# A change to a kernel

A Trainium2 kernel in raw Bass. Each change is traced through the code before it is run; then its result is given, and at the end why.

## The inputs

The reference program's inputs, by name, type and shape:

~~~text
L0_attn_x: float32 [2, 1024, 128]
L0_attn_Wq: float32 [4, 128, 128]
L0_attn_bq: float32 [4, 128]
L0_attn_Wk: float32 [4, 128, 128]
L0_attn_bk: float32 [4, 128]
L0_attn_Wv: float32 [4, 128, 128]
L0_attn_bv: float32 [4, 128]
L0_attn_Wo: float32 [4, 128, 128]
L0_attn_bo: float32 [4, 128]
L0_attn_u_bias: float32 [4, 16, 8]
L0_attn_W1: float32 [4, 512, 128]
L0_attn_b1: float32 [4, 512]
L0_attn_W2: float32 [4, 128, 512]
L0_attn_b2: float32 [4, 128]
L0_attn_ln1_w: float32 [4, 128]
L0_attn_ln1_b: float32 [4, 128]
L0_attn_ln2_w: float32 [4, 128]
L0_attn_ln2_b: float32 [4, 128]
L0_ffn_W: float32 [128, 128]
L0_ffn_b: float32 [128]
L0_ffn_lora_down: float32 [4, 100]
L0_ffn_lora_up: float32 [50, 4]
L0_ffn_down_aux: float32 [100, 128]
L0_ffn_up_aux: float32 [128, 50]
L1_attn_wq: float32 [16, 64, 128]
L1_attn_wk: float32 [16, 64, 128]
L1_attn_wv: float32 [16, 64, 128]
L1_attn_wo: float32 [128, 1024]
L1_ffn_gate_w: float32 [8, 128]
L1_ffn_wg: float32 [8, 128, 176]
L1_ffn_wu: float32 [8, 128, 176]
L1_ffn_wd: float32 [8, 176, 128]
L1_ffn_swg: float32 [128, 352]
L1_ffn_swu: float32 [128, 352]
L1_ffn_swd: float32 [352, 128]
~~~

## The kernel

This version passes the check below. Parts that the changes do not touch are left out, as marked.

~~~python
from contextlib import ExitStack
import numpy as np
import concourse.bass as bass
from concourse import mybir
F32 = mybir.dt.float32
BF16 = mybir.dt.bfloat16
ALU = mybir.AluOpType
ACT = mybir.ActivationFunctionType
AX_X = mybir.AxisListType.X
P = 128
NB, S, D = 2, 1024, 128
T = NB * S
NT = T // P
CH = 512
# ... lines 15 to 20 stand in the diff
NF = FF // P
TERMS = [(0, 0), (0, 1), (0, 2), (1, 0), (1, 1), (2, 0)]
HALF = len(TERMS) * HD0
KROWS = 2 * HALF
KMAX = KROWS + 2
SB_ = S // P
# ... lines 27 to 35 left out
WQ, WQS, WK, WV, WO = range(5)
VC = ["bq", "bqs", "u", "us", "bk", "ln1w", "ln1b", "ln2w", "ln2b", "b1_0", "b1_1", "b1_2", "b1_3"]
COL = {n: i for i, n in enumerate(VC)}
NVC = len(VC)
VB = {"bv": 0, "bo": 1, "b2": 2}
SB_ = S // P
# ... lines 42 to 51 left out
NA = len(A_LIST)
# ... lines 53 to 63 left out
    return out
V_LN, V_PROJ, V_A = NC, 3 * NC, NA + 1
V_GROUP = V_A + S // CH
# ... lines 67 to 72 stand in the diff
A_LAYER = A_K + NG * A_B + A_G
USES = [len(range(u, NG, 3)) for u in range(3)]
STEPS1 = [[(b, ib) for b in range(NB)] for ib in range(TPC)] + [[(b, ib)] for b in range(NB) for ib in range(TPC, SB_)]
# ... lines 76 to 110 left out
def place(first, last, kind, u, which):
    own, before = vec_only(pair_items(first, last)), vec_only(pair_items(False, False))
# ... lines 113 to 115 left out
V_R = V_START + LAYERS * V_LAYER
# ... lines 117 to 127 left out
PV0 = 3 + LAYERS * NG * NS
CX0 = 2 + LAYERS * NG * (S // CH)
assert V_PAIR % 2 == 0 and NS1 % BUF1 == 0 and P_SLOT + V1_PROJ <= NS1 and M_SLOT < SLOTS
assert len(group_items(False)) == V_GROUP and V_LAYER % 2 == 0 and A_LAYER % 2 == 0
def at(items, kind, which):
    return [i for i, (_, k, w) in enumerate(items) if (k, w) == (kind, which)][0]
def m_item(g):
# ... lines 135 to 140 stand in the diff
def up_at(j):
    return max(2 * j - 1, 0)
def build(nc, x_d, wa_d, w1_d, w2_d, vc_d, vb_d, wt_d, fb_d, ld_d, da_d, lu_d, ua_d, rot_d, pos_d,
          qkv1_d, wo1_d, gate_d, moe_d, out_d):
    q_scr = nc.dram_tensor("q_scr", [NB, H0, KROWS, S], BF16, kind="Internal").ap()
    k_scr = nc.dram_tensor("k_scr", [NB, H0, HALF, S], BF16, kind="Internal").ap()
    p_scr = nc.dram_tensor("p_scr", [3, HD0, S], BF16, kind="Internal").ap()
    with ExitStack() as ctx:
        def sb(name, shape, dt=F32):
            return ctx.enter_context(nc.sbuf_tensor(name, shape, dt))
        def sem(name):
            return ctx.enter_context(nc.semaphore(name))
        vecb = [ctx.enter_context(nc.psum_tensor(f"vecb{i}", [P, CH], F32)) for i in range(2)]
        actb = [ctx.enter_context(nc.psum_tensor(f"actb{i}", [P, 2, CH], F32)) for i in range(2)]
        ctxb = ctx.enter_context(nc.psum_tensor("ctxb", [P, 2, CH], F32))
        h = sb("h", [P, NT, D])
        res = sb("res", [P, NT, D])
        xn = sb("xn", [P, NT, D])
        xnT = sb("xnT", [P, T])
        vtok = sb("vtok", [P, NT, D])
        att = sb("att", [P, NT, D])
# ... lines 162 to 168 left out
        wa = sb("wa", [P, 5, D])
        w1 = sb("w1", [P, FF])
        w2 = sb("w2", [P, NF, D])
        vc = sb("vc", [P, NVC])
        vb = sb("vb", [P, 3, D])
        bu = sb("bu", [P, 2])
        ident = sb("ident", [P, P])
# ... lines 176 to 178 left out
        half = sb("half", [P, NT])
        stats = sb("stats", [P, NT, 6])
        mv = sb("mv", [P, NT, 2])
        vare = sb("vare", [P, NT])
        rstd = sb("rstd", [P, NT])
# ... lines 184 to 196 left out
        rtmp, kf = hid[:, 2, :], hid[:, 3, :]
# ... lines 198 to 202 left out
        parts = {"k": kp[:, :, :], "q": pparts[:, 0], "r": pparts[:, 1]}
        whole = {"k": kf, "q": qf, "r": rf}
# ... lines 205 to 211 left out
        wr = kst[:, :, :, :].rearrange("p u h t -> p (u h t)").bitcast(F32)[:, 0:14 * NT * NE]\
            .rearrange("p (k t e) -> p k t e", k=14, t=NT)
        names = {}
        def s(name):
            if name not in names:
                names[name] = sem(name)
            return names[name]
# ... lines 219 to 224 stand in the diff
        UNITS = [(b, w) for b in range(NB) for w in ("k", "q", "r")]
        NU, NW = len(UNITS), len(UNITS) // NB
        SCR = 3 * len(TERMS)
        def split(eng, l, b):
            col = slice(b * S, (b + 1) * S)
            for n in range(NW + 1):
                if n < NW:
                    w = UNITS[n][1]
                    eng.wait_ge(s("part1"), l * NU + b * NW + n + 1)
                    eng.tensor_tensor(whole[w][:, col], whole[w][:, col], parts[w][:, 0, col],
                                      ALU.subtract).then_inc(s(f"remainder{b}"), 1)
                if n:
                    w = UNITS[n - 1][1]
                    eng.wait_ge(s("part2"), l * NU + b * NW + n)
# ... lines 239 to 242 left out
        def _(sp):
            def load(dst, src, name):
                sp.dma_start(dst, src).then_inc(s(name), 16)
            tok = "(t p) d -> p t d"
# ... lines 247 to 252 stand in the diff
            load(lws[0:LORA_U, LORA_R + LORA_U:], ua_d, "lora_in")
            load(lw[0:LORA_D, 0, :], da_d, "lora_in")
            load(w2[:, 0, :], wt_d, "lora_in")
            load(vb[:, 0, :], fb_d.partition_broadcast(P), "lora_in")
            sp.wait_ge(s("pos_part3"), 1)
            load(p_scr.rearrange("k d t -> d k t"), kp[0:HD0, :, 0:S], "pos_out")
            sp.wait_ge(s("pos_out"), 16)
            for t, (_, kpart) in enumerate(TERMS):
                for u in range(3):
                    for r in range(GH):
                        load(kst[t * HD0:(t + 1) * HD0, u, r, :], p_scr[kpart], "pos_in")
            def stack_load(g):
                u, (b, hg) = g % 3, divmod(g, GPB)
# ... lines 266 to 276 stand in the diff
                        sp.wait_ge(s("scr_out0"), 16 * SCR * (l + 1))
                        for g in range(2):
                            stack_load(g)
                        sp.wait_ge(s("vec_read"), vec_read(V_START + l * V_LAYER + V_LN + 2 * NC - 1))
                        stack_load(2)
                    for part in range(3):
                        if part < 2:
                            sp.wait_ge(s(("part1", "part2")[part]), l * NU + n + 1)
                        else:
                            sp.wait_ge(s(f"part3_{b}"), l * NW + n % NW + 1)
# ... lines 287 to 291 left out
                for g in range(NG):
                    sp.wait_ge(s("vec_read"), vec_read(V_START + l * V_LAYER + m_item(g)))
                    for k in range(2):
                        load(qst[KROWS + k:KROWS + k + 1, g % 3].rearrange("p h (i t) -> p (h i) t", t=P),
                             nm[:, k, :], "maxrow_in")
                    if 1 <= g and g + 2 < NG:
                        sp.wait_ge(s("act_full"), l * A_LAYER + A_K + g * A_B)
# ... lines 299 to 304 stand in the diff
                load(mw[:, u, :], moe_d[u], f"moe_in{u}")
            with sp.Fori(1, MOE_TURNS) as i:
                for u in range(2):
                    sp.wait_ge(s("vec_full"), V_MOE + (i - 1) * MOE_V + down_at((u + 1) * NC - 1) + 1)
                    load(mw[:, u, :], moe_d[i * 2 + u], f"moe_in{u}")
            def head_weights(hd, par):
                load(w1[:, par * 3 * HD1:(par + 1) * 3 * HD1], qkv1_d[hd], f"head_in{par}")
            def pair_weights(j, base, first, last):
                for u in range(2):
                    if not last:
                        sp.wait_ge(s("vec_full"), V_P0 if first and not u else
                                   base + place(first, last, "P", u - 1, V1_PROJ - 1) + 1)
                        head_weights(2 * j + u + 2, u)
                    if not u:
                        if not first:
                            sp.wait_ge(s("vec_full"), base + place(first, last, "Y", -1, HALVES + 1) + 1)
# ... lines 321 to 327 left out
            sp.wait_ge(s("vec_read"), vec_read(V_P1 + (H1 // 2 - 2) * V_PAIR + len(vec_only(pair_items(False, True))) - 1))
            load(out_d.rearrange(tok, p=P), res[:, :, :], "out_done")
            sp.wait_ge(s("out_done"), 16)
        @block.gpsimd
        def _(pool):
            pool.memset(ident[:, :], 0.0).then_inc(s("pool_zero"), 1)
            pool.memset(amask[:, :], 0.0).then_inc(s("pool_zero"), 1)
            pool.memset(vst[:, :, :, :, :], 0.0).then_inc(s("pool_zero"), 1)
            pool.memset(half[:, :], -0.5).then_inc(s("half_set"), 1)
# ... lines 337 to 341 left out
            pool.affine_select(out=bmask[:, :], in_=bmask[:, :], compare_op=ALU.is_ge, fill=NEG, base=0,
                               pattern=[[1, P]], channel_multiplier=-1).then_inc(s("ident_set"), 1)
            pool.affine_select(out=ident[:, :], in_=ident[:, :], compare_op=ALU.not_equal, fill=1.0, base=0,
                               pattern=[[-1, P]], channel_multiplier=1).then_inc(s("ident_set"), 1)
            pool.affine_select(out=amask[:, CH - P:CH], in_=amask[:, CH - P:CH], compare_op=ALU.is_ge, fill=NEG,
                               base=0, pattern=[[-1, P]], channel_multiplier=1).then_inc(s("amask_set"), 1)
# ... lines 348 to 360 stand in the diff
            pool.wait_ge(s("pos_part2"), 1)
# ... lines 362 to 368 stand in the diff
                    row = vb[:, which:which + 1, :].to_broadcast([P, NT, D])
                    pool.tensor_tensor(h[:, :, :], h[:, :, :], row, ALU.add).then_inc(s("bias_added"), 1)
                def stage_v(g):
# ... lines 372 to 374 left out
                    src = vtok[:, b * SB_:(b + 1) * SB_, hg * GH * HD0:(hg + 1) * GH * HD0]
                    pool.tensor_copy(vst[:, g % 2, :, :, 0:HD0],
                                     src.rearrange("p t (h d) -> p t h d", h=GH)).then_inc(s("vst_ready"), 1)
# ... lines 378 to 390 stand in the diff
                    pool.wait_ge(s("act_full"), A_MOE + i * MOE_J - (1 - u) * NC)
                    alone(pool, "pool_seen")
                    pool.tensor_copy(ownb[:, u, :], mw[0:KFULL, u, 3 * P:4 * P]).then_inc(s("owner_ready"), 1)
        @block.scalar
        def _(act):
            act.sem_inc(s("act_read"), 2)
            act.sem_inc(s("ctx_read"), 2)
            act.wait_ge(s("pos_in"), 16)
            act.activation(kp[0:HD0, 0, 0:S], kf[0:HD0, 0:S], ACT.Copy).then_inc(s("pos_part1"), 1)
            act.wait_ge(s("pos_remainder"), 1)
            act.activation(kp[0:HD0, 1, 0:S], kf[0:HD0, 0:S], ACT.Copy).then_inc(s("pos_part2"), 1)
            act.wait_ge(s("pos_out"), 16)
# ... lines 403 to 427 stand in the diff
                        act.wait_ge(s("prob_read"), 3 + (l * NG + g) * NS + C_END[c] + 1)
                        if g:
                            act.wait_ge(s("vec_full"), vbase + t_item(g - 1, c) + 1)
                        act.activation(osb[:, c, :], ctxb[:, c, :], ACT.Copy).then_inc(s("ctx_read"), 1)
                    for st, (c, jb, i0, w) in enumerate(STEPS):
                        act.wait_ge(s("prob_read"), (l * NG + g) * NS + st + 1)
                        for pr in range(GH // 2):
                            k = A_K + g * A_B + st * (GH // 2) + pr
                            act.wait_ge(s("act_full"), base + k + 1)
                            act.activation(prob[:, (g * NS + st) % 3, 2 * pr:2 * pr + 2, 0:w],
                                           actb[k % 2][:, :, 0:w], ACT.Exp, scale=SCALE0).then_inc(s("act_read"), 1)
# ... lines 439 to 441 left out
                for n in range(A_G):
                    cp, m = divmod(n, NF)
                    k = A_K + NG * A_B + n
                    act.wait_ge(s("act_full"), base + k + 1)
                    act.activation(hid[:, m, cp * 2 * CH:(cp + 1) * 2 * CH],
                                   actb[k % 2][:, :, :].rearrange("p a t -> p (a t)"), ACT.Gelu,
                                   bias=vc[:, COL["b1_0"] + m:COL["b1_0"] + m + 1]).then_inc(s("act_read"), 1)
            act.wait_ge(s("route"), 3)
            act.activation(wr[:, 1], wr[:, 1], ACT.Exp).then_inc(s("route_exp"), 1)
            with act.Fori(0, MOE_TURNS) as i:
                for j in range(MOE_J):
                    act.wait_ge(s("act_full"), A_MOE + i * MOE_J + j + 1)
                    act.activation(moeb[:, 0, j % 2, :], actb[j % 2][:, 0, :], ACT.Silu).then_inc(s("silu"), 1)
                    act.activation(moeb[:, 1, j % 2, :], actb[j % 2][:, 1, :], ACT.Copy).then_inc(s("act_read"), 1)
            def pair_exp(j, base, first, last):
                for kind, u, n in pair_items(first, last):
# ... lines 458 to 461 left out
                    if n >= BUF1 or u or not first:
                        un, m = u - (n < BUF1), (n - BUF1) % NS1
                        x = -(-len(blocks1(m)) // TPC) - 1
                        act.wait_ge(s("vec_full"), base + place(first, last, "T", un, (m, x)) + 1)
                    if u or not first:
                        act.wait_ge(s("vec_read"), vec_read(base + place(first, last, "V", u - 1, n)))
                    src, dst = pairs[n % BUF1][:, :, :].rearrange("p u t -> p (u t)"), prob1[:, n % BUF1, :]
                    for i, (b, ib) in enumerate(STEPS1[n]):
                        col = slice(i * CH, i * CH + (ib + 1) * P)
                        ins = act.activation(dst[:, col], src[:, col], ACT.Exp, bias=nmax[:, n, i:i + 1],
                                             accum_out=zsum[:, n, i:i + 1])
                    ins.then_inc(s("act_read"), 1)
# ... lines 474 to 478 left out
        def _(pe):
            pe.sem_inc(s("prob_read"), 3)
            pe.wait_ge(s("ident_set"), 3)
            def vec_bank(idx, par):
# ... lines 483 to 489 stand in the diff
                mm.then_inc(s("vec_full"), 1)
            def add_mask(scores):
                return pe.matmul(scores, identb[:, :], bmask[:, :], start=False, stop=True)
# ... lines 493 to 497 left out
            pe.matmul(bank[0:LORA_R, 0:D], lws[0:LORA_D, 0:LORA_R], lw[0:LORA_D, 0, :], start=True,
                      stop=True).then_inc(s("vec_full"), 1)
            bank = vec_bank(k + 1, k + 1)
            pe.wait_ge(s("vec_read"), vec_read(k))
            pe.matmul(bank[0:LORA_U, 0:D], lws[0:LORA_R, LORA_R:LORA_R + LORA_U], lw[0:LORA_R, 1, :], start=True,
                      stop=True).then_inc(s("vec_full"), 1)
            bank = vec_bank(k + 2, k + 2)
            pe.wait_ge(s("vec_read"), vec_read(k + 1))
            pe.matmul(bank[:, 0:D], lw[0:LORA_U, 2, :], lws[0:LORA_U, LORA_R + LORA_U:], start=True,
                      stop=True).then_inc(s("vec_full"), 1)
            pe.wait_ge(s("vec_read"), vec_read(k + 2))
            for c in range(NC):
# ... lines 510 to 515 left out
                mm.then_inc(s("vec_full"), 1)
            pe.wait_ge(s("pos_in"), 16 * POS_DMAS)
            pe.wait_ge(s("ones_set"), 2)
            with pe.Fori(0, LAYERS) as l:
                vbase = V_START + l * V_LAYER
                abase = l * A_LAYER
                def vbank(k):
                    return vec_bank(vbase + k, V_START + k)
                def dense(k, w, c):
# ... lines 525 to 545 stand in the diff
                        t = c * TPC + j
                        mm = pe.matmul(bank[:, j * P:(j + 1) * P], xnT[:, t * P:(t + 1) * P], wa[:, WV, :],
                                       start=True, stop=True)
                    mm.then_inc(s("vec_full"), 1)
                def pass_a(g, k, i):
# ... lines 551 to 554 left out
                    pe.matmul(bank[:, 0:w], qst[0:KROWS, g % 3, r, ib * P:(ib + 1) * P],
                              kst[0:KROWS, g % 3, r, k0:k0 + w], start=True, stop=True).then_inc(s("vec_full"), 1)
                def maxima(g, k):
                    bank = vbank(k)
                    pe.wait_ge(s("max_ready"), l * NG + g + 1)
                    pe.transpose(bank[0:GH * SB_, 0:P], mxa[:, :, :].rearrange("p h i -> p (h i)"),
                                 ident[:, :]).then_inc(s("vec_full"), 1)
                def pass_b(g, st, pr):
# ... lines 563 to 565 left out
                    if True:
                        k = A_K + g * A_B + st * (GH // 2) + pr
                        pe.wait_ge(s("act_read"), abase + k + 1)
# ... lines 569 to 574 left out
                        mm.then_inc(s("act_full"), 1)
                def pv(g, st):
# ... lines 577 to 581 left out
                    pe.wait_ge(s("act_read"), act_read(abase + A_K + g * A_B + 2 * st + 1))
# ... lines 583 to 586 left out
                def turn(g, k, c):
# ... lines 588 to 591 left out
                    mm.then_inc(s("vec_full"), 1)
# ... lines 593 to 595 left out
                for g in range(NG):
                    items = group_items(g == NG - 1)
                    for slot in range(SLOTS):
# ... lines 599 to 614 left out
                        if not last_turn:
                            vec_item(2)
                        if slot >= LAG:
# ... lines 618 to 644 stand in the diff
                        pe.wait_ge(s("act_read"), abase + k + 1)
                        for x in range(2):
                            c = 2 * cp + x
                            mm = pe.matmul(actb[k % 2][:, x, :], w1[:, m * P:(m + 1) * P],
                                           xnT[:, c * CH:(c + 1) * CH], start=True, stop=True)
# ... lines 650 to 655 stand in the diff
                        for m in range(NF):
                            mm = pe.matmul(bank[:, j * P:(j + 1) * P], hid[:, m, t * P:(t + 1) * P], w2[:, m, :],
# ... lines 658 to 664 stand in the diff
            for t in range(NT):
                mm = pe.matmul(bank[:, t * NE:(t + 1) * NE], xnT[:, t * P:(t + 1) * P], vc[:, 0:NE],
                               start=True, stop=True)
            mm.then_inc(s("vec_full"), 1)
            pe.wait_ge(s("route"), N_ROUTE)
            for c in range(NC):
                idx = V_R + NC + 1 + c
# ... lines 672 to 675 left out
                mm.then_inc(s("vec_full"), 1)
            pe.wait_ge(s("vec_read"), vec_read(V_MOE - 1))
            with pe.Fori(0, MOE_TURNS) as i:
                def down(j):
# ... lines 680 to 686 left out
                    mm.then_inc(s("vec_full"), 1)
                for j in range(MOE_J):
# ... lines 689 to 692 left out
                    pe.wait_ge(s("act_read"), A_MOE + i * MOE_J + j + 1)
# ... lines 694 to 696 left out
                    pe.matmul(actb[j % 2][:, 1, :], ownb[:, u, :], wT[:, c * CH:(c + 1) * CH],
                              start=True, stop=True).then_inc(s("act_full"), 1)
                    k = up_at(j)
                    bank = vec_bank(V_MOE + i * MOE_V + k, V_MOE + k)
                    pe.matmul(bank[:, :], mw[:, u, P:2 * P], tokens, start=True, stop=True)\
                        .then_inc(s("vec_full"), 1)
# ... lines 703 to 735 left out
            def pair(j, base, pbase, first, last):
                v = 0
                for kind, u, x in pair_items(first, last):
# ... lines 739 to 748 left out
                    if kind == "T":
                        n, part = x
                        pe.wait_ge(s("act_read"), act_read(A_H + (2 * j + u) * NS1 + n))
                        for i, (_, _, col) in enumerate(blocks1(n)[part * TPC:(part + 1) * TPC]):
                            mm = pe.transpose(bank[:, i * P:(i + 1) * P], prob1[:, n % BUF1, col:col + P], ident[:, :])
                        mm.then_inc(s("vec_full"), 1)
                    if kind == "V":
                        m = -(-len(blocks1(x)) // TPC) - 1
                        pe.wait_ge(s("vec_read"), vec_read(base + place(first, last, "T", u, (x, m))))
# ... lines 758 to 762 left out
                        mm.then_inc(s("vec_full"), 1)
                    if kind == "X":
                        n = [n for n in range(NS1) for b, ib in STEPS1[n] if (b * SB_ + ib) // TPC == x][-1]
                        pe.wait_ge(s("vec_read"), vec_read(base + place(first, last, "V", u, n)))
                        for i in range(TPC):
                            mm = pe.transpose(bank[:, i * P:(i + 1) * P], att[:, x * TPC + i, :], ident[:, :])
                        mm.then_inc(s("vec_full"), 1)
                    if kind == "Y":
                        pe.wait_ge(s("vec_read"), vec_read(base + place(first, last, "X", u, x)))
# ... lines 772 to 776 left out
                        mm.then_inc(s("vec_full"), 1)
# ... lines 778 to 783 left out
        def _(dve):
            dve.sem_inc(s("vec_read"), 2)
            dve.memset(kst[KROWS:KMAX, :, :, :].rearrange("p u h t -> p (u h t)"), 1.0).then_inc(s("ones_set"), 1)
            def full(idx):
# ... lines 788 to 808 stand in the diff
            k = NC
            full(k)
            dve.tensor_copy(lw[0:LORA_R, 1, :], vecb[k % 2][0:LORA_R, 0:D]).then_inc(s("vec_read"), 1)
            full(k + 1)
            dve.tensor_copy(lw[0:LORA_U, 2, :], vecb[(k + 1) % 2][0:LORA_U, 0:D]).then_inc(s("vec_read"), 1)
            full(k + 2)
            dve.wait_ge(s("lora_in"), 96)
            dve.tensor_tensor(lw[:, 0, :], vecb[k % 2][:, 0:D], w2[:, 0, :], ALU.add).then_inc(s("vec_read"), 1)
            dve.wait_ge(s("res_in"), 16)
            dve.tensor_tensor(res[:, :, :], res[:, :, :], vb[:, 0:1, :].to_broadcast([P, NT, D]),
                              ALU.add).then_inc(s("res_bias"), 1)
            dve.wait_ge(s("res_bias"), 1)
            for c in range(NC):
# ... lines 822 to 824 left out
                dve.tensor_tensor(part, vecb[idx % 2][:, :].rearrange("p (t d) -> p t d", t=TPC), part,
                                  ALU.add).then_inc(s("vec_read"), 1)
# ... lines 827 to 834 left out
            with dve.Fori(0, LAYERS) as l:
                vbase = V_START + l * V_LAYER
                def bank_of(k):
                    return vecb[(V_START + k) % 2]
                def affine(k, c, w, b):
                    full(vbase + k)
# ... lines 841 to 856 stand in the diff
                    dve.tensor_scalar(qf[:, col], bank_of(k)[:, :], vc[:, COL["bq"]:COL["bq"] + 1], None, ALU.add)
                    dve.scalar_tensor_tensor(out=rf[:, col], in0=bank_of(k)[:, :], scalar=bu[:, 0:1],
                                             in1=rot[:, 0, pos], op0=ALU.add, op1=ALU.mult)\
                        .then_inc(s("vec_read"), 1)
                    full(vbase + k + 1)
                    dve.scalar_tensor_tensor(out=rtmp[:, col], in0=bank_of(k + 1)[:, :], scalar=bu[:, 1:2],
                                             in1=rot[:, 1, pos], op0=ALU.add, op1=ALU.mult)\
                        .then_inc(s("rot_half"), 1)
                    dve.wait_ge(s("rot_half"), l * NC + c + 1)
                    dve.tensor_tensor(rf[:, col], rf[:, col], rtmp[:, col], ALU.add).then_inc(s("vec_read"), 1)
                    if c == S // CH - 1:
                        split(dve, l, 0)
                for c in range(NC):
                    k = V_LN + 2 * NC + c
                    full(vbase + k)
                    dve.tensor_tensor(vtok[:, c * TPC:(c + 1) * TPC, :],
                                      bank_of(k)[:, :].rearrange("p (t d) -> p t d", t=TPC),
                                      vb[:, VB["bv"]:VB["bv"] + 1, :].to_broadcast([P, TPC, D]),
                                      ALU.add).then_inc(s("vec_read"), 1)
                def maximum(k, i):
# ... lines 877 to 879 left out
                    row_max(bank_of(k), out, w, diagonal, False).then_inc(s("vec_read"), 1)
# ... lines 881 to 909 left out
                for g in range(NG):
                    for k, (_, kind, x) in enumerate(group_items(g == NG - 1)):
                        k += V_G0 + g * V_GROUP
                        if kind == "A":
                            maximum(k, x)
                        if kind == "M":
                            combine(g + 1, k)
# ... lines 917 to 945 stand in the diff
            n_route = [0]
            def route(ins):
                n_route[0] += 1
                ins.then_inc(s("route"), 1)
                dve.wait_ge(s("route"), n_route[0])
            idx = V_R + NC
# ... lines 952 to 998 left out
                dve.tensor_copy(wT[:, c * CH:(c + 1) * CH], vecb[idx % 2][0:KFULL, :]).then_inc(s("vec_read"), 1)
# ... lines 1000 to 1016 left out
                    dve.tensor_tensor(hb, hb, moeb[:, 1, j % 2, :], ALU.mult).then_inc(s("vec_read"), 1)
# ... lines 1018 to 1022 left out
            def project(idx, par_v, par, n):
                full(idx)
                bank = vecb[par_v % 2]
                if n < NC:
                    col = slice(n * CH, (n + 1) * CH)
                    dve.tensor_scalar(hid[0:HD1, 2 * par, col], bank[0:HD1, :], SCALE1, None, ALU.mult)
                    dve.tensor_copy(hid[0:HD1, 2 * par + 1, col], bank[HD1:2 * HD1, :]).then_inc(s("vec_read"), 1)
# ... lines 1030 to 1036 left out
            def pair(j, base, pbase, first, last):
                v = 0
                for kind, u, x in pair_items(first, last):
                    par = u % 2
                    if kind == "S":
# ... lines 1042 to 1044 left out
                        src = pairs[x % BUF1]
                        src = src[:, :, 0:w] if len(STEPS1[x]) > 1 else src[:, :, :].rearrange("p u t -> p (u t)")[:, 0:w]
# ... lines 1047 to 1070 left out
                        dve.tensor_copy(osb[:, X_BUF[x], :], bank[:, :]).then_inc(s("vec_read"), 1)
# ... lines 1072 to 1154 left out
~~~

## The check

Each version is built for the chip and then run in the instruction-level simulator with its race detector on. The run must end, and the outputs must be finite and agree with the reference within bounds. A version can fail by a data race, a semaphore race, a deadlock, NaN or inf, wrong values, a read of memory that it has not written, or a refusal by the build. The simulator fills memory that was never written with NaN and refuses most reads of bytes that still belong to an earlier tile.

## Change 1, to the kernel above

~~~diff
--- before.py
+++ after.py
@@ -15,6 +15,7 @@
 NC = T // CH
 TPC = CH // P
 LAYERS, H0, HD0, FF = 4, 16, 8, 512
+NTB, CB = NT // NB, NC // NB
 GH = 4
 NG = NB * H0 // GH
 GPB = NG // NB
@@ -67,6 +68,10 @@
 V_ATT = V_A + (NG - 1) * V_GROUP + S // CH
 V_LAYER = V_LN + V_PROJ + V_ATT + 4 * NC
 V_START = 2 * NC + 3
+LN_AT = [b * 3 * CB + x for b in range(NB) for x in range(CB)]
+Q_AT = [b * 3 * CB + CB + 2 * x for b in range(NB) for x in range(CB)]
+X_AT = [b * 2 * CB + x for b in range(NB) for x in range(CB)]
+O_AT = [b * 2 * CB + CB + x for b in range(NB) for x in range(CB)]
 V_G0 = V_LN + V_PROJ + V_A
 V_POST = V_LN + V_PROJ + V_ATT
 A_K, A_B, A_G = NC // 2, NS * GH // 2, 2 * NF
@@ -135,6 +140,7 @@
     return V_G0 - 1 if g == 0 else V_G0 + (g - 1) * V_GROUP + at(group_items(False), "M", 0)
 def t_item(g, c):
     return V_G0 + g * V_GROUP + at(group_items(g == NG - 1), "T", c)
+LN_LAST = "last"
 N_ROUTE = 31
 def down_at(j):
     return 2 * j + 2 if j < MOE_J - 1 else 2 * MOE_J - 1
@@ -219,6 +225,8 @@
         def vec_read(idx):
             return idx + 3
         act_read = vec_read
+        def ln_count(n, b):
+            return NB * 2 * LAYERS + 3 + b if n is LN_LAST else NB * n + b
         def alone(eng, name):
             eng.sem_inc(s(name), 1)
         block = ctx.enter_context(nc.Block())
@@ -247,6 +255,8 @@
             load(h[:, :, :], x_d.rearrange(tok, p=P), "x_in")
             load(res[:, :, :], x_d.rearrange(tok, p=P), "res_in")
             load(kf[0:HD0, 0:S], pos_d, "pos_in")
+            for dst, src in ((vc[:, :], vc_d), (wa[:, :, :], wa_d), (w1[:, :], w1_d)):
+                load(dst, src[0], "weights_in")
             load(rot[:, :, :], rot_d, "rot_in")
             load(lws[0:LORA_D, 0:LORA_R], ld_d, "lora_in")
             load(lws[0:LORA_R, LORA_R:LORA_R + LORA_U], lu_d, "lora_in")
@@ -266,11 +276,20 @@
                 hs = slice(hg * GH, (hg + 1) * GH)
                 load(qst[0:KROWS, u], q_scr[b, hs].rearrange("h r t -> r h t"), f"stack_in{u}")
                 load(kst[HALF:KROWS, u], k_scr[b, hs].rearrange("h r t -> r h t"), f"stack_in{u}")
-            with sp.Fori(0, LAYERS) as l:
-                sp.wait_ge(s("vec_read"), V_START + 2 + l * V_LAYER)
-                for dst, src in ((vc[:, :], vc_d), (wa[:, :, :], wa_d), (vb[:, :, :], vb_d), (w1[:, :], w1_d),
-                                 (w2[:, :, :], w2_d)):
-                    load(dst, src[l], "weights_in")
+            sp.wait_ge(s("vec_read"), V_START + 2)
+            load(vb[:, :, :], vb_d[0], "weights_in")
+            load(w2[:, :, :], w2_d[0], "w2_in")
+            def next_weights(l):
+                sp.wait_ge(s("vec_full"), V_START + l * V_LAYER + V_POST + O_AT[-1] + 1)
+                load(wa[:, :, :], wa_d[l + 1], "weights_in")
+                sp.wait_ge(s("bias_added"), 2 * l + 2)
+                load(vb[:, :, :], vb_d[l + 1], "weights_in")
+                sp.wait_ge(s("act_read"), act_read((l + 1) * A_LAYER - 1))
+                load(vc[:, :], vc_d[l + 1], "weights_in")
+                load(w1[:, :], w1_d[l + 1], "weights_in")
+                sp.wait_ge(s("vec_full"), V_START + (l + 1) * V_LAYER)
+                load(w2[:, :, :], w2_d[l + 1], "w2_in")
+            def layer(l, last):
                 for n, (b, w) in enumerate(UNITS):
                     col = slice(b * S, (b + 1) * S)
                     if n == NW:
@@ -299,6 +318,11 @@
                         if g + 2 == GPB:
                             sp.wait_ge(s("scr_out1"), 16 * SCR * (l + 1))
                         stack_load(g + 2)
+                if not last:
+                    next_weights(l)
+            with sp.Fori(0, LAYERS - 1) as l:
+                layer(l, False)
+            layer(LAYERS - 1, True)
             sp.wait_ge(s("vec_read"), vec_read(V_R - 1))
             load(vc[:, 0:NE], gate_d, "gate_in")
             for u in range(2):
@@ -348,13 +372,17 @@
             pool.memset(vst[:, :, :, :, HD0:HD0 + 1].rearrange("p u a h o -> p (u a h) o"), 1.0)\
                 .then_inc(s("ones_set"), 1)
             pool.wait_ge(s("half_set"), 1)
-            def ln_rstd(n, eps):
-                pool.wait_ge(s("ln_aggr"), NT * (n + 1))
+            def ln_rstd(n, b, eps):
+                k, tiles = ln_count(n, b), slice(b * NTB, (b + 1) * NTB)
+                pool.wait_ge(s("ln_aggr"), NTB * (k + 1))
                 alone(pool, "pool_seen")
-                pool.tensor_scalar(vare[:, :], mv[:, :, 1], eps, None, ALU.add).then_inc(s("ln_eps"), 1)
-                pool.wait_ge(s("ln_eps"), n + 1)
-                pool.tensor_tensor(rstd[:, :], vare[:, :], half[:, :], ALU.pow).then_inc(s("ln_rstd"), 1)
-            ln_rstd(0, 1e-5)
+                pool.tensor_scalar(vare[:, tiles], mv[:, tiles, 1], eps, None, ALU.add).then_inc(s("ln_eps"), 1)
+                pool.wait_ge(s("ln_eps"), k + 1)
+                pool.tensor_tensor(rstd[:, tiles], vare[:, tiles], half[:, tiles], ALU.pow)\
+                    .then_inc(s("ln_rstd"), 1)
+            for b in range(NB):
+                ln_rstd(0, b, 1e-5)
+            ln_rstd(1, 0, 1e-6)
             pool.wait_ge(s("pos_part1"), 1)
             pool.tensor_tensor(kf[0:HD0, 0:S], kf[0:HD0, 0:S], kp[0:HD0, 0, 0:S],
                                ALU.subtract).then_inc(s("pos_remainder"), 1)
@@ -362,7 +390,7 @@
             pool.tensor_tensor(kp[0:HD0, 2, 0:S], kf[0:HD0, 0:S], kp[0:HD0, 1, 0:S],
                                ALU.subtract).then_inc(s("pos_part3"), 1)
             with pool.Fori(0, LAYERS) as l:
-                ln_rstd(1 + 2 * l, 1e-6)
+                ln_rstd(1 + 2 * l, 1, 1e-6)
                 split(pool, l, 1)
                 def add_row(which, n_ln):
                     pool.wait_ge(s("ln_xn"), NT * (n_ln + 1))
@@ -378,13 +406,16 @@
                 pool.wait_ge(s("vec_read"), vec_read(V_START + l * V_LAYER + V_LN + V_PROJ - 1))
                 for g in range(2):
                     stage_v(g)
-                pool.wait_ge(s("weights_in"), 80 * (l + 1))
+                pool.wait_ge(s("weights_in"), 64 * (l + 1))
                 add_row(VB["bo"], 1 + 2 * l)
                 for g in range(2, NG):
                     stage_v(g)
-                ln_rstd(2 + 2 * l, 1e-6)
+                for b in range(NB):
+                    ln_rstd(2 + 2 * l, b, 1e-6)
                 add_row(VB["b2"], 2 + 2 * l)
-            ln_rstd(1 + 2 * LAYERS, 1e-5)
+                ln_rstd(3 + 2 * l, 0, 1e-6)
+            for b in range(NB):
+                ln_rstd(LN_LAST, b, 1e-5)
             with pool.Fori(0, MOE_TURNS) as i:
                 for u in range(2):
                     pool.wait_ge(s(f"moe_in{u}"), 16 * (i + 1))
@@ -403,25 +434,29 @@
             with act.Fori(0, LAYERS) as l:
                 base = l * A_LAYER
                 vbase = V_START + l * V_LAYER
-                act.wait_ge(s("weights_in"), 80 * (l + 1))
-                for n in range(NU + 1):
-                    if n < NU:
-                        b, w = UNITS[n]
-                        col = slice(b * S, (b + 1) * S)
-                        if w == "k":
-                            act.wait_ge(s("act_full"), base + b + 1)
-                            act.activation(kf[:, col], actb[b % 2][:, :, :].rearrange("p a t -> p (a t)"),
-                                           ACT.Identity, bias=vc[:, COL["bk"]:COL["bk"] + 1])\
-                                .then_inc(s("act_read"), 1)
-                            act.wait_ge(s("act_read"), act_read(base + b))
-                        else:
-                            act.wait_ge(s("vec_read"), vec_read(vbase + V_LN + (b + 1) * NC - 1))
-                        act.activation(parts[w][:, 0, col], whole[w][:, col], ACT.Copy).then_inc(s("part1"), 1)
-                    if n:
-                        b, w = UNITS[n - 1]
-                        col = slice(b * S, (b + 1) * S)
-                        act.wait_ge(s(f"remainder{b}"), l * NW + UNITS.index((b, w)) % NW + 1)
-                        act.activation(parts[w][:, 1, col], whole[w][:, col], ACT.Copy).then_inc(s("part2"), 1)
+                act.wait_ge(s("weights_in"), 64 * (l + 1))
+                def first_part(b, w):
+                    col = slice(b * S, (b + 1) * S)
+                    if w == "k":
+                        act.wait_ge(s("act_full"), base + b + 1)
+                        act.activation(kf[:, col], actb[b % 2][:, :, :].rearrange("p a t -> p (a t)"),
+                                       ACT.Identity, bias=vc[:, COL["bk"]:COL["bk"] + 1])\
+                            .then_inc(s("act_read"), 1)
+                        act.wait_ge(s("act_read"), act_read(base + b))
+                    else:
+                        act.wait_ge(s("vec_read"), vec_read(vbase + Q_AT[(b + 1) * CB - 1] + 1))
+                    act.activation(parts[w][:, 0, col], whole[w][:, col], ACT.Copy).then_inc(s("part1"), 1)
+                def second_part(n):
+                    b, w = UNITS[n]
+                    col = slice(b * S, (b + 1) * S)
+                    act.wait_ge(s(f"remainder{b}"), l * NW + n % NW + 1)
+                    act.activation(parts[w][:, 1, col], whole[w][:, col], ACT.Copy).then_inc(s("part2"), 1)
+                for n in range(NU):
+                    first_part(*UNITS[n])
+                    if n % NW:
+                        second_part(n - 1)
+                    if n % NW == NW - 1:
+                        second_part(n)
                 act.wait_ge(s("scr_out1"), 16 * SCR * (l + 1))
                 for g in range(NG):
                     def evacuate(c):
@@ -483,7 +518,7 @@
                 pe.wait_ge(s("vec_read"), idx + 1)
                 return vecb[par % 2]
             def transposes(idx, par, src, c, n_ln):
-                pe.wait_ge(s("ln_xn"), NT * n_ln + TPC * (c + 1))
+                pe.wait_ge(s("ln_xn"), NTB * ln_count(n_ln, 0) + TPC * (c + 1))
                 bank = vec_bank(idx, par)
                 for j in range(TPC):
                     mm = pe.transpose(bank[:, j * P:(j + 1) * P], src[:, c * TPC + j, :], ident[:, :])
@@ -525,21 +560,20 @@
                     bank = vbank(k)
                     pe.matmul(bank[:, :], w, xnT[:, c * CH:(c + 1) * CH], start=True,
                               stop=True).then_inc(s("vec_full"), 1)
-                for c in range(NC):
-                    transposes(vbase + c, V_START + c, xn, c, 1 + 2 * l)
-                pe.wait_ge(s("weights_in"), 80 * (l + 1))
+                pe.wait_ge(s("weights_in"), 64 * (l + 1))
                 for b in range(NB):
-                    pe.wait_ge(s("vec_read"), vec_read(vbase + (b + 1) * NC // 2 - 1))
+                    for c in range(b * CB, (b + 1) * CB):
+                        transposes(vbase + LN_AT[c], V_START + LN_AT[c], xn, c, 1 + 2 * l)
+                    pe.wait_ge(s("vec_read"), vec_read(vbase + LN_AT[c]))
                     pe.wait_ge(s("act_read"), abase + b + 1)
-                    for x in range(2):
-                        c = b * 2 + x
+                    for x in range(CB):
+                        c = b * CB + x
                         mm = pe.matmul(actb[b % 2][:, x, :], wa[:, WK, :], xnT[:, c * CH:(c + 1) * CH],
                                        start=True, stop=True)
                     mm.then_inc(s("act_full"), 1)
-                    for x in range(2):
-                        c = b * 2 + x
-                        dense(V_LN + 2 * c, wa[:, WQ, :], c)
-                        dense(V_LN + 2 * c + 1, wa[:, WQS, :], c)
+                    for c in range(b * CB, (b + 1) * CB):
+                        dense(Q_AT[c], wa[:, WQ, :], c)
+                        dense(Q_AT[c] + 1, wa[:, WQS, :], c)
                 for c in range(NC):
                     bank = vbank(V_LN + 2 * NC + c)
                     for j in range(TPC):
@@ -618,27 +652,26 @@
                             pv(g, slot - LAG)
                         for n in range(early + (not last_turn), len(vec)):
                             vec_item(n)
-                for c in range(NC):
-                    k = V_POST + c
-                    bank = vbank(k)
-                    if c == 0:
-                        pe.wait_ge(s("vec_read"), vec_read(vbase + V_POST - 1))
-                    for j in range(TPC):
-                        mm = pe.transpose(bank[:, j * P:(j + 1) * P], att[:, c * TPC + j, :], ident[:, :])
-                    mm.then_inc(s("vec_full"), 1)
-                for c in range(NC):
-                    k = V_POST + NC + c
-                    bank = vbank(k)
-                    pe.wait_ge(s("vec_read"), vec_read(vbase + V_POST + c))
-                    for j in range(TPC):
-                        t = c * TPC + j
-                        mm = pe.matmul(bank[:, j * P:(j + 1) * P], xnT[:, t * P:(t + 1) * P], wa[:, WO, :],
-                                       start=True, stop=True)
-                    mm.then_inc(s("vec_full"), 1)
-                for c in range(NC):
-                    k = V_POST + 2 * NC + c
-                    transposes(vbase + k, V_START + k, xn, c, 2 + 2 * l)
-                for cp in range(2):
+                for b in range(NB):
+                    for c in range(b * CB, (b + 1) * CB):
+                        bank = vbank(V_POST + X_AT[c])
+                        if c == 0:
+                            pe.wait_ge(s("vec_read"), vec_read(vbase + V_POST - 1))
+                        for j in range(TPC):
+                            mm = pe.transpose(bank[:, j * P:(j + 1) * P], att[:, c * TPC + j, :], ident[:, :])
+                        mm.then_inc(s("vec_full"), 1)
+                    for c in range(b * CB, (b + 1) * CB):
+                        bank = vbank(V_POST + O_AT[c])
+                        pe.wait_ge(s("vec_read"), vec_read(vbase + V_POST + X_AT[c]))
+                        for j in range(TPC):
+                            t = c * TPC + j
+                            mm = pe.matmul(bank[:, j * P:(j + 1) * P], xnT[:, t * P:(t + 1) * P], wa[:, WO, :],
+                                           start=True, stop=True)
+                        mm.then_inc(s("vec_full"), 1)
+                for cp in range(NB):
+                    for c in range(cp * CB, (cp + 1) * CB):
+                        k = V_POST + 2 * NC + c
+                        transposes(vbase + k, V_START + k, xn, c, 2 + 2 * l)
                     pe.wait_ge(s("vec_read"), vec_read(vbase + V_POST + 2 * NC + 2 * cp + 1))
                     for m in range(NF):
                         k = A_K + NG * A_B + cp * NF + m
@@ -650,6 +683,8 @@
                         mm.then_inc(s("act_full"), 1)
                 for c in range(NC):
                     bank = vbank(V_POST + 3 * NC + c)
+                    if c == 0:
+                        pe.wait_ge(s("w2_in"), 16 * (l + 1))
                     pe.wait_ge(s("act_read"), act_read(abase + A_K + NG * A_B + (c // 2) * NF + NF - 1))
                     for j in range(TPC):
                         t = c * TPC + j
@@ -658,7 +693,7 @@
                                            start=(m == 0), stop=(m == NF - 1))
                     mm.then_inc(s("vec_full"), 1)
             for c in range(NC):
-                transposes(V_R + c, V_R + c, xn, c, 1 + 2 * LAYERS)
+                transposes(V_R + c, V_R + c, xn, c, LN_LAST)
             pe.wait_ge(s("vec_read"), vec_read(V_R + NC - 1))
             pe.wait_ge(s("gate_in"), 16)
             bank = vec_bank(V_R + NC, V_R + NC)
@@ -788,21 +823,27 @@
                 dve.wait_ge(s("vec_full"), idx + 1)
             def own(idx):
                 dve.wait_ge(s("vec_read"), idx + 2)
-            def layer_norm(n, src, dst):
-                if not isinstance(n, int) or n:
-                    dve.wait_ge(s("ln_xn"), NT * n)
-                for t in range(NT):
+            def ln_stats(n, b, src):
+                k, tiles = ln_count(n, b), range(b * NTB, (b + 1) * NTB)
+                if not isinstance(n, int) or n or b:
+                    dve.wait_ge(s("ln_xn"), NTB * (k - b))
+                for t in tiles:
                     dve.bn_stats(stats[:, t, :], src[:, t, :]).then_inc(s("ln_stat"), 1)
-                dve.wait_ge(s("ln_stat"), NT * (n + 1))
+                dve.wait_ge(s("ln_stat"), NTB * (k + 1))
                 alone(dve, "dve_seen")
-                for t in range(NT):
+                for t in tiles:
                     dve.bn_aggr(mv[:, t, :], stats[:, t, :]).then_inc(s("ln_aggr"), 1)
-                dve.wait_ge(s("ln_rstd"), n + 1)
-                for t in range(NT):
+            def ln_apply(n, b, src, dst):
+                dve.wait_ge(s("ln_rstd"), ln_count(n, b) + 1)
+                for t in range(b * NTB, (b + 1) * NTB):
                     dve.tensor_scalar(dst[:, t, :], src[:, t, :], mv[:, t, 0:1], rstd[:, t:t + 1],
                                       ALU.subtract, ALU.mult).then_inc(s("ln_xn"), 1)
             dve.wait_ge(s("x_in"), 16)
-            layer_norm(0, h, h)
+            for b in range(NB):
+                ln_stats(0, b, h)
+                ln_apply(0, b, h, h)
+            ln_stats(1, 0, h)
+            ln_apply(1, 0, h, xn)
             for c in range(NC):
                 full(c)
                 dve.tensor_copy(xnT[:, c * CH:(c + 1) * CH], vecb[c % 2][:, :]).then_inc(s("vec_read"), 1)
@@ -841,16 +882,20 @@
                     dve.tensor_scalar(xnT[:, c * CH:(c + 1) * CH], bank_of(k)[:, :], vc[:, COL[w]:COL[w] + 1],
                                       vc[:, COL[b]:COL[b] + 1], ALU.mult, ALU.add).then_inc(s("vec_read"), 1)
                 own(vbase)
-                layer_norm(1 + 2 * l, h, xn)
-                dve.wait_ge(s("weights_in"), 80 * (l + 1))
+                dve.wait_ge(s("weights_in"), 64 * (l + 1))
                 for j, (x, y) in enumerate((("bq", "u"), ("bqs", "us"))):
                     dve.tensor_tensor(bu[:, j:j + 1], vc[:, COL[x]:COL[x] + 1], vc[:, COL[y]:COL[y] + 1],
                                       ALU.add).then_inc(s("bu_ready"), 1)
                 dve.wait_ge(s("bu_ready"), 2 * (l + 1))
                 for c in range(NC):
-                    affine(c, c, "ln1w", "ln1b")
-                for c in range(NC):
-                    k = V_LN + 2 * c
+                    if c % CB == 0:
+                        if c:
+                            ln_apply(1 + 2 * l, 1, h, xn)
+                        for x in range(c, c + CB):
+                            affine(LN_AT[x], x, "ln1w", "ln1b")
+                        if not c:
+                            ln_stats(1 + 2 * l, 1, h)
+                    k = Q_AT[c]
                     col = slice(c * CH, (c + 1) * CH)
                     pos = slice(c * CH % S, c * CH % S + CH)
                     full(vbase + k)
@@ -917,29 +962,43 @@
                             negate(g + 1, k)
                         if kind == "T":
                             context(g, k, x)
-                for c in range(NC):
-                    full(vbase + V_POST + c)
-                    dve.tensor_copy(xnT[:, c * CH:(c + 1) * CH], bank_of(V_POST + c)[:, :])\
-                        .then_inc(s("vec_read"), 1)
                 def add_to_h(k, c):
                     full(vbase + k)
                     part = h[:, c * TPC:(c + 1) * TPC, :]
                     dve.tensor_tensor(part, bank_of(k)[:, :].rearrange("p (t d) -> p t d", t=TPC), part,
                                       ALU.add).then_inc(s("vec_read"), 1)
                 dve.wait_ge(s("bias_added"), 2 * l + 1)
-                for c in range(NC):
-                    add_to_h(V_POST + NC + c, c)
-                own(vbase + V_POST + 2 * NC)
-                layer_norm(2 + 2 * l, h, xn)
-                for c in range(NC):
-                    affine(V_POST + 2 * NC + c, c, "ln2w", "ln2b")
+                for b in range(NB):
+                    for c in range(b * CB, (b + 1) * CB):
+                        full(vbase + V_POST + X_AT[c])
+                        dve.tensor_copy(xnT[:, c * CH:(c + 1) * CH], bank_of(V_POST + X_AT[c])[:, :])\
+                            .then_inc(s("vec_read"), 1)
+                    for c in range(b * CB, (b + 1) * CB):
+                        add_to_h(V_POST + O_AT[c], c)
+                    if b:
+                        ln_apply(2 + 2 * l, 0, h, xn)
+                    own(vbase + V_POST + O_AT[c] + 1)
+                    ln_stats(2 + 2 * l, b, h)
+                for b in range(NB):
+                    if b:
+                        ln_apply(2 + 2 * l, b, h, xn)
+                    for c in range(b * CB, (b + 1) * CB):
+                        affine(V_POST + 2 * NC + c, c, "ln2w", "ln2b")
                 dve.wait_ge(s("bias_added"), 2 * l + 2)
                 for c in range(NC):
                     add_to_h(V_POST + 3 * NC + c, c)
+                    if c == CB - 1:
+                        own(vbase + V_POST + 3 * NC + c + 1)
+                        ln_stats(3 + 2 * l, 0, h)
+                    if c == NC - 2:
+                        ln_apply(3 + 2 * l, 0, h, xn)
             own(V_R)
             dve.tensor_tensor(res[:, :, :], res[:, :, :], h[:, :, :], ALU.add).then_inc(s("res_ready"), 1)
             dve.wait_ge(s("res_ready"), 1)
-            layer_norm(1 + 2 * LAYERS, res, xn)
+            for b in range(NB):
+                ln_stats(LN_LAST, b, res)
+            for b in range(NB):
+                ln_apply(LN_LAST, b, res, xn)
             for c in range(NC):
                 full(V_R + c)
                 dve.tensor_copy(xnT[:, c * CH:(c + 1) * CH], vecb[(V_R + c) % 2][:, :]).then_inc(s("vec_read"), 1)
~~~

### Trace

1. Inventory in diff order.
 - Constants: `NTB`=8, `CB`=2; `LN_AT`=[0,1,6,7], `Q_AT`=[2,4,8,10], `X_AT`=[0,1,4,5], `O_AT`=[2,3,6,7]; `LN_LAST`; `ln_count`.
 - SP: early loads of `vc`, `wa`, `w1`; later `vb`, `w2`; `next_weights`; the last layer peeled; new semaphore `w2_in`, `weights_in` now 64 a layer.
 - Pool: `ln_rstd` by halves of `mv`, `vare`, `rstd`; new call order.
 - ACT: order of first and second parts; `vec_read` threshold through `Q_AT`.
 - PE: `ln_xn` threshold; LN, K and Q interleaved by batch; X/O interleaved; FFN1 interleaved with LN2 transposes; `w2_in` wait.
 - DVE: `layer_norm` split into `ln_stats` and `ln_apply`, moved across layer boundaries; matching X/O order.

2. Do the vec indices agree between producer and consumer? PE in a layer issues LN 0,1, Q 2..5, LN 6,7, Q 8..11, then V from `V_LN + 2 * NC` = 12. DVE runs `affine` 0,1, Q at 2 and 4 (each with k+1), `affine` 6,7, Q at 8 and 10, then 12..15. Both streams ascend by one. The post section is X 0,1, O 2,3, X 4,5, O 6,7, LN2 8..11, FFN2 12..15 on both sides. `vec_bank(idx)` waits `idx + 1`, which is `vec_read(idx-2)`, so each bank is free before reuse. Indices agree.

3. Are the LN counts dense? Pool order: (0,0),(0,1),(1,0) give 0,1,2; in the loop 3+4l, 4+4l, 5+4l, 6+4l. At l=3 these are 15,16,17,18. `LN_LAST` gives 16+3+b = 19,20. DVE produces stats in that same order: (1+2l,1), (2+2l,0), (2+2l,1), (3+2l,0). The `ln_stat`, `ln_aggr`, `ln_eps` and `ln_rstd` thresholds therefore name one producer event each, and each has one incrementing engine. The final transposes wait 8*19 + 4(c+1) = 156..168, and 21 half norms give 168.

4. Does early reuse of `mv`, `stats` or `rstd` race with the previous apply? `ln_stats` waits `ln_xn >= NTB * (k - b)`. For (2,0), k=4, 32: both LN1 halves are applied. For (2,1), k-b=4, 32: the last reader of half 1 was count 3, covered. For (3,0), k=6, 48. For (3,1) in the next layer, k-b=6, 48. For `LN_LAST`, 152 covers count 18. Pool writes `rstd` only after `ln_aggr`, whose producer followed that wait, so the ordering carries over. Halves touch disjoint columns. No overlap remains.

5. Is `xn` overwritten before PE has transposed it? `ln_apply(3+2l,0)` writes tiles 0..7; their last reader is LN2 transposes c=0,1, whose `vec_full` DVE met in `affine`. `ln_apply(1+2l,1)` writes tiles 8..15, last read by LN2 c=2,3, also met. `ln_apply(2+2l,0)` follows `affine` 0,1. The final apply over tiles 0..7 follows the 152 wait, so write after write is ordered too.

6. Who last wrote `h` before each stats? The Trainium skill's VectorE page says the DRAIN does not make a same-engine read-after-write safe, so a wait is required. Post-O: b=0 uses `own(...+O_AT[1]+1)`, index 4, equal to `vec_read(3)`; b=1 uses index 8, equal to `vec_read(7)`. End of layer: after c=1, `own(...3*NC+2)` equals `vec_read` of that add. Half 1 in the next layer follows `own(vbase)`, which covers c=3. For n=1, half 0, `ln_xn>=16` covers the in-place norm. The prologue's later adds wait on `res_bias`; the lines naming their destination are partly left out, but that wait points to `res`.

7. Pool adds to `h`: `add_row(bo)` waits `ln_xn >= 16*(2+2l)`; at l=0, 32, meaning counts 0..3 have read `h`. `add_row(b2)` waits 48, counts 4 and 5 applied. DVE adds only after `bias_added` 2l+1 and 2l+2. The bo wait now precedes the X copies, but pool reaches that row without needing X, so no cycle.

8. Deadlock across `split`? DVE runs `split(dve,l,0)` after Q c=1 and before LN half 1 is applied, so PE cannot yet issue batch 1's K. ACT for b=0: first k, first q, second k, first r, second q, second r, with no wait on batch 1. DVE needs part1 = 1,2,3 and part2 = 1,2,3, all supplied. First q waits `Q_AT[1]+1` = 5, the real last rotation item; for b=1, 11. Had ACT kept the old order, the second part of r would sit behind batch 1's k; the new loop removes that. Batch 1 is split on pool, which has issued `ln_rstd(1+2l,1)` beforehand. That rstd needs stats placed by DVE after `affine` 0,1. It closes without a cycle.

9. Weights. l=0: three early loads plus `vb` give 64. `vb` and `w2` wait `V_START+2` = `vec_read(V_START-1)`, beyond the prologue's reads of `vb[:,0]` and `w2[:,0]`. The definitions of `lw` and `lws` are left out, so an alias with `wa` or `w1` cannot be judged. `next_weights`: `wa` waits the last WO matmul; `vb` waits b2's add; `vc` and `w1` wait the last Gelu, which follows FFN1 and the LN2 affines; `w2` waits `V_START+(l+1)*V_LAYER`, the last FFN2 item. DMA increments may arrive in any order, but every consumer waits for all four, 64(l+1), and the next round cannot begin until that layer's last WO matmul has run. `w2_in` has one load a layer. Totals: three calls plus the initial load serve four layers.

10. Does PE's earlier `weights_in` wait hang? It sits at a layer's start; SP's loads for it depend only on layer l's O, b2 add and Gelus, all already issued. DVE's tail `ln_apply(3+2l,0)` needs pool's last `ln_rstd`, which waits on stats after FFN2 c=1, also free of new weights.

11. `xnT`: X overwrites chunks 2,3 only after DVE has met `vec_full` of the O items that read chunks 0,1, and the chunks are disjoint. `affine` for LN2 chunk c waits a `vec_full` issued after O; the skill's TensorE page says matmuls complete in program order. FFN1 for cp waits the `vec_read` of index 8+2cp+1, both affines of that half. K for batch b waits `LN_AT` 1 or 7, the second affine.

12. SP's `stack_load(2)` threshold `V_LN+2*NC-1` = 11 is still the last Q item. Operand shapes are half-width slices of the same tiles; no operand newly lands on an illegal engine or memory.

13. Forecast: no fault is established in the printed lines. The riskiest new access is the early LN1 half 0 at the end of the layer, reading `h` and rewriting `mv` and `xn`; `own(vbase + V_POST + 3 * NC + c + 1)` and the `ln_xn` wait of 48 close it. The residual risk is hidden aliasing of `lw`, `qf` or `rf`.

Verdict before the run: it passes the check (chance of passing: 86 in 100).

### Result

The version passed the check.

## Why change 1 passed

A near version deadlocked:

~~~text
DeadlockException: Deadlock detected!
simulate(): machine quiescent with 14 timeline(s) still parked — deadlock:
  Core 0: DVE waits for an instruction of its own.
  The program has branches, so an instruction said to be still to come may never run.
  Core 0: DVE is stuck at I-11507 (BNStats, kernel.py:831): ln_xn (Sem146) is 152 and must be >= 160. DVE I-11526 (TensorScalarPtr, kernel.py:839) would add 1, but comes 17 instructions after this wait, on the same engine; 15 more instructions would add to it.
  Core 0: PE is stuck at I-6565 (EventSemaphore, jus
~~~

From that version to this one:

~~~diff
--- before.py
+++ after.py
@@ -827,5 +827,5 @@
                 k, tiles = ln_count(n, b), range(b * NTB, (b + 1) * NTB)
                 if not isinstance(n, int) or n or b:
-                    dve.wait_ge(s("ln_xn"), NTB * k)
+                    dve.wait_ge(s("ln_xn"), NTB * (k - b))
                 for t in tiles:
                     dve.bn_stats(stats[:, t, :], src[:, t, :]).then_inc(s("ln_stat"), 1)
~~~

The easiest place to break is the last norm. There DVE runs `ln_stats(LN_LAST, b, res)` for both halves before either `ln_apply(LN_LAST, b, res, xn)`. `ln_count` gives k = 19 and 20 for the halves, and only `ln_apply` increments `ln_xn`, eight per half.

Before that norm, 19 halves (counts 0 to 18) are applied, so `ln_xn` is 8*19 = 152. The line `dve.wait_ge(s("ln_xn"), NTB * (k - b))` asks for 152 on both halves. That can be met, and it covers every earlier reader of `mv`.

The near version asked for `NTB * k`, which is 160 for the second half. Its message shows exactly this: DVE at a BNStats, `ln_xn` 152 where 160 is needed, and the first instruction that would add 1 later on the same engine. PE is printed as stuck too; likely it follows from that stop.

The other calls would meet both formulas, because half 0 is applied before the half 1 statistics: with `NTB * k`, (0,1) asks 8, (1,1) asks 24 and (2,1) asks 40 at the first trip; with `NTB * (k - b)` they ask 0, 16 and 32. Only the last norm separates them.

The deciding rule comes from the code and the message: an in-order engine cannot wait for an increment that it issues later.

The trace in hindsight. The forecast was right. Step 4 came nearest: it computed the deciding values, k-b = 4, 6 and the 152 for `LN_LAST`, but used them only against overwriting. No step asked whether DVE can meet the wait before its own later applies, and step 8 looked for cycles only around `split`. The aliases of `lw` and `lws` (step 9) and the other hidden ones named in step 13 rested on left-out lines; the pass settles them for this simulated run only. Chip behaviour is not run.

To carry over. When a normalisation is split into halves whose statistics and applies are reordered, compute each same-engine wait at every call site, the last one included, and check both that its increments precede it in program order and that they cover the reused buffers.
